# A change to a kernel

A Trainium2 kernel in Tile. Each change is traced through the code before it is run; then its result is given, and at the end why.

## The kernel

This version passes the check below. Parts that the changes do not touch are left out, as marked.

~~~python
from contextlib import ExitStack
import concourse.bass as bass
import concourse.tile as tile
from concourse import mybir
from concourse.masks import make_identity
from concourse._compat import with_exitstack
F32 = mybir.dt.float32
I32 = mybir.dt.int32
U8 = mybir.dt.uint8
AF = mybir.ActivationFunctionType
ALU = mybir.AluOpType
AX = mybir.AxisListType
PSUM = bass.MemoryType.PSUM
P = 128
BN_EPS = 0.001
LN_EPS = 1e-5
SLOPE = 0.2
NEG0 = -1e30
NEG = -9e15 / SLOPE
V_BIAS1, V_GAMMA1, V_BETA1, V_BIAS2, V_GAMMA2, V_BETA2, V_BW, V_A1, V_A2, V_L2, V_L3 = (
    0, 2, 4, 6, 7, 8, 9, 10, 11, 12, 16)
N_VECS = 20
BF16 = mybir.dt.bfloat16
F8 = mybir.dt.float8e4
U32 = mybir.dt.uint32
TINY = 2.0 ** -9
SHIFT = 40.0
LOW, HIGH = 1e-26, 1e36
# ... lines 29 to 42 left out
):
    nc = tc.nc
    B, N, D = x.shape
    assert D == P and N % 512 == 0
    C = N // P
    H = N // 512
    G = C // 4
    const = ctx.enter_context(tc.tile_pool(name="const", bufs=1))
    state = ctx.enter_context(tc.tile_pool(name="state", bufs=1))
    small = ctx.enter_context(tc.tile_pool(name="small", bufs=4))
    ps_big = ctx.enter_context(tc.tile_pool(name="ps_big", bufs=2, space=PSUM))
    ps_tr = ctx.enter_context(tc.tile_pool(name="ps_tr", bufs=2, space=PSUM))
    ps_acc = ctx.enter_context(tc.tile_pool(name="ps_acc", bufs=2, space=PSUM))
    ident = const.tile([P, P], F32, name="ident")
    make_identity(nc, ident)
    vec = const.tile([P, N_VECS], F32, name="vec")
    nc.sync.dma_start(vec, vecs)
    k1_sb = const.tile([P, 2 * D], F32, name="k1_sb")
    nc.sync.dma_start(k1_sb, k1)
    k2_sb = const.tile([P, 2, D], F32, name="k2_sb")
    nc.sync.dma_start(k2_sb, k2.rearrange("(h p) d -> p h d", p=P))
    w1_sb = const.tile([P, D], F32, name="w1_sb")
    nc.sync.dma_start(w1_sb, w1)
    bw_row = const.tile([P, D], F32, name="bw_row")
    nc.sync.dma_start(bw_row, b_w.to_broadcast([P, D]))
    ba_col = const.tile([P, 1], F32, name="ba_col")
    nc.sync.dma_start(ba_col, b_a.to_broadcast([P, 1]))
    a1_rep = const.tile([P, P], F32, name="a1_rep")
    nc.vector.tensor_copy(a1_rep, vec[:, V_A1:V_A1 + 1].to_broadcast([P, P]))
    neg_half = const.tile([P, C], F32, name="neg_half")
    nc.vector.memset(neg_half, -0.5)
    negm = const.tile([P, B * C], F32, name="negm")
    rsum = const.tile([P, B * C], F32, name="rsum")
    stats1 = const.tile([P, 2, B * H, 6], F32, name="stats1")
    stats2 = const.tile([P, B * H, 6], F32, name="stats2")
    hid = [state.tile([P, N], F32, name=f"hid{b}") for b in range(B)]
    def rsqrt(dst, var, eps, n):
        t = small.tile([P, C], F32, name="rs_t")
        nc.gpsimd.tensor_scalar(t[:, :n], var, eps, 1.0, ALU.add, ALU.mult)
        nc.gpsimd.tensor_tensor(dst, t[:, :n], neg_half[:, :n], ALU.pow)
    def transpose_to(dst, src):
        for g in range(G):
            pt = ps_tr.tile([P, 4, P], F32, name="pt")
            for k in range(4):
                c = 4 * g + k
                nc.tensor.transpose(pt[:, k, :], src[:, c * P:(c + 1) * P], ident)
            nc.scalar.copy(dst[:, 4 * g:4 * g + 4, :], pt)
    def batch_norm_affine(scale, shift, stats, bias, gamma, beta):
        mv = small.tile([P, 2], F32, name="bn_mv")
        nc.vector.bn_aggr(mv, stats)
        rstd = small.tile([P, 1], F32, name="bn_rstd")
        rsqrt(rstd, mv[:, 1:2], BN_EPS, 1)
        nc.vector.tensor_mul(scale, rstd, gamma)
        mean = small.tile([P, 1], F32, name="bn_mean")
        nc.vector.tensor_add(mean, mv[:, 0:1], bias)
        off = small.tile([P, 1], F32, name="bn_off")
        nc.vector.tensor_sub(off, bias, mean)
        nc.vector.scalar_tensor_tensor(shift, off, scale, beta, ALU.mult, ALU.add)
    with tc.tile_pool(name="l0", bufs=3) as l0, tc.tile_pool(name="wn", bufs=2) as wnp:
        def masked_logits(b, c, with_max):
            at = l0.tile([P, N], I32, name="at", bufs=4)
            nc.sync.dma_start(at, adjt[b, c * P:(c + 1) * P, :])
            pen = l0.tile([P, N], F32, name="pen", bufs=2)
            nc.vector.tensor_scalar(pen, at, 0.0, NEG0, ALU.is_equal, ALU.mult)
            lg = l0.tile([P, N], F32, name="lg")
            nc.vector.tensor_tensor(lg, at, pen, ALU.add)
            if with_max is not None:
                nc.vector.tensor_reduce(with_max, lg, AX.X, ALU.max)
            return lg
        for b in range(B):
            xn = l0.tile([P, C, D], F32, name="xn", bufs=2)
            nc.sync.dma_start(xn, x[b].rearrange("(c p) d -> p c d", p=P))
            for h in range(H):
                wn = wnp.tile([P, C, 512], F32, name="wn")
                for q in range(4):
                    c = 4 * h + q
                    col = b * C + c
                    mx = small.tile([P, 1], F32, name="mx")
                    lg = masked_logits(b, c, mx)
                    nc.vector.tensor_scalar(negm[:, col:col + 1], mx, -1.0, None, ALU.mult)
                    sm = small.tile([P, 1], F32, name="sm")
                    nc.scalar.activation(lg, lg, AF.Exp, bias=negm[:, col:col + 1], accum_out=sm)
                    rs = small.tile([P, 1], F32, name="rs")
# ... lines 126 to 130 left out
                pz = ps_acc.tile([P, 512], F32, name="pacc")
# ... lines 132 to 135 left out
                pr = ps_big.tile([P, 2, 512], F32, name="pbig")
# ... lines 137 to 140 left out
        scale1 = const.tile([P, 2], F32, name="scale1")
        shift1 = const.tile([P, 2], F32, name="shift1")
# ... lines 143 to 147 left out
        for b in range(B):
            rbn = l0.tile([P, 2, N], F32, name="rbn", bufs=2)
            for h in range(H):
                cols = slice(h * 512, (h + 1) * 512)
                pr = ps_big.tile([P, 2, 512], F32, name="pbig")
# ... lines 153 to 157 left out
            vn = l0.tile([P, C, D], F32, name="vn", bufs=2)
            for g in range(G):
                pv = ps_tr.tile([P, 4, P], F32, name="pt")
# ... lines 161 to 169 left out
            pp = [ps_acc.tile([P, 512], F32, name="pacc") for _ in range(H)]
# ... lines 171 to 181 left out
    zero = const.tile([P, 1], F32, name="zero")
    nc.vector.memset(zero, 0.0)
    scale2 = const.tile([P, 1], F32, name="scale2")
    shift2 = const.tile([P, 1], F32, name="shift2")
    batch_norm_affine(scale2, shift2, stats2.rearrange("p n k -> p (n k)"), zero,
                      vec[:, V_GAMMA2:V_GAMMA2 + 1], vec[:, V_BETA2:V_BETA2 + 1])
    loads = ctx.enter_context(tc.tile_pool(name="loads", bufs=2))
    masks = ctx.enter_context(tc.tile_pool(name="masks", bufs=C))
    rows = ctx.enter_context(tc.tile_pool(name="rows", bufs=2))
    work = ctx.enter_context(tc.tile_pool(name="work", bufs=1))
    class Norm:
        def __init__(self):
            self.res = rows.tile([P, C, D], F32, name="res", bufs=1)
            self.mv = small.tile([P, C, 2], F32, name="ln_mv", bufs=2)
        def collect(self, c):
            st = small.tile([P, 6], F32, name="ln_st")
            nc.vector.bn_stats(st, self.res[:, c, :])
            nc.vector.bn_aggr(self.mv[:, c, :], st)
        def apply(self):
            rstd = small.tile([P, C], F32, name="ln_rstd", bufs=2)
            rsqrt(rstd, self.mv[:, :, 1], LN_EPS, C)
            y = rows.tile([P, C, D], F32, name="xl")
            for c in range(C):
                nc.vector.tensor_scalar(y[:, c, :], self.res[:, c, :], self.mv[:, c, 0:1],
                                        rstd[:, c:c + 1], ALU.subtract, ALU.mult)
            return y
    def residual_of_transposed(src, xin):
        norm = Norm()
        for g in range(G):
            pt = ps_tr.tile([P, 4, P], F32, name="pt")
            for k in range(4):
                c = 4 * g + k
                nc.tensor.transpose(pt[:, k, :], src[:, c * P:(c + 1) * P], ident)
            nc.vector.tensor_add(norm.res[:, 4 * g:4 * g + 4, :], pt, xin[:, 4 * g:4 * g + 4, :])
            for k in range(4):
                norm.collect(4 * g + k)
        return norm.apply()
    def transposed(xl):
        xt = work.tile([P, N], F32, name="xt")
        transpose_to(xt.rearrange("p (c d) -> p c d", d=P), xl.rearrange("p c d -> p (c d)"))
        return xt
    def attention_layer(b, xin):
        xt = transposed(xin)
        ph = ps_big.tile([P, N], F32, name="pbig")
# ... lines 226 to 228 left out
        ht = work.tile([P, N], F32, name="ht")
        nc.scalar.activation(ht, ph, AF.Identity, bias=vec[:, V_BW:V_BW + 1])
        ps1 = ps_big.tile([P, N], F32, name="pbig")
# ... lines 232 to 234 left out
        s1 = work.tile([P, N], F32, name="s1")
        nc.scalar.copy(s1, ps1)
        ps2 = ps_tr.tile([P, 4, P], F32, name="pt")
# ... lines 238 to 240 left out
        s2 = small.tile([P, C], F32, name="s2", bufs=2)
        nc.vector.tensor_scalar(s2, ps2[:, 0, :C], ba_col, None, ALU.add)
        hn = work.tile([P, C, D], F32, name="hn")
        phn = ps_big.tile([P, C, D], F32, name="pbig")
# ... lines 245 to 247 left out
        po = [ps_acc.tile([P, 512], F32, name="pacc") for _ in range(H)]
        for c in range(C):
            at = loads.tile([P, N], I32, name="adjt", bufs=3)
            nc.sync.dma_start(at, adjt[b, c * P:(c + 1) * P, :])
            pen = work.tile([P, N], F32, name="penalty", bufs=2)
            nc.vector.tensor_scalar(pen, at, 0.0, NEG, ALU.is_le, ALU.mult)
            e = work.tile([P, N], F32, name="e", bufs=3)
            nc.vector.scalar_tensor_tensor(e, s1, s2[:, c:c + 1], pen, ALU.add, ALU.add)
            nc.vector.scalar_tensor_tensor(e, e, SLOPE, e, ALU.mult, ALU.max)
            nm = small.tile([P, 1], F32, name="nm")
            nc.vector.tensor_reduce(nm, e, AX.X, ALU.max, negate=True)
            sm = small.tile([P, 1], F32, name="sm")
            nc.scalar.activation(e, e, AF.Exp, bias=nm, accum_out=sm)
            rs = small.tile([P, 1], F32, name="rs")
            nc.vector.reciprocal(rs, sm)
            hs = work.tile([P, D], F32, name="hs", bufs=2)
# ... lines 264 to 267 left out
        ot = work.tile([P, N], F32, name="ht")
# ... lines 269 to 271 left out
    def relation_masks(b):
        ms = []
        for c in range(C):
            an = loads.tile([P, N], I32, name="adjn")
            nc.sync.dma_start(an, adj[b, c * P:(c + 1) * P, :])
            m = masks.tile([P, 4, N], U8, name="mask")
            for k in range(4):
                nc.vector.tensor_scalar(m[:, k, :], an, float(k + 1), None, ALU.is_equal)
            ms.append(m)
        return ms
    def relation_layer(xin, ms, v0):
        xt = transposed(xin)
        hw = []
        for k in range(4):
            t = work.tile([P, N], F32, name="hw", bufs=4)
# ... lines 287 to 289 left out
        def weights(c):
            e = work.tile([P, N], F32, name="e", bufs=3)
            nc.gpsimd.memset(e, NEG)
            for k in range(4):
                ps = ps_big.tile([P, N], F32, name="pbig")
# ... lines 295 to 300 left out
            nm = small.tile([P, 1], F32, name="nm")
            nc.vector.tensor_reduce(nm, e, AX.X, ALU.max, negate=True)
            sm = small.tile([P, 1], F32, name="sm")
            nc.scalar.activation(e, e, AF.Exp, bias=nm, accum_out=sm)
            rs = small.tile([P, 1], F32, name="rs")
            nc.vector.reciprocal(rs, sm)
            return e, rs
        def combine(c, e, rs):
            et = work.tile([P, C, P], F32, name="et", bufs=2)
            transpose_to(et, e)
            po = ps_acc.tile([P, 512], F32, name="pacc")
            for m in range(C):
                nc.tensor.matmul(po[:, :D], et[:, m, :], xin[:, m, :], start=(m == 0),
                                 stop=(m == C - 1))
            nc.vector.scalar_tensor_tensor(norm.res[:, c, :], po[:, :D], rs, xin[:, c, :],
                                           ALU.mult, ALU.add)
            norm.collect(c)
        last = None
# ... lines 319 to 325 left out
    for b in range(B):
        x0 = loads.tile([P, C, D], F32, name="x0")
        nc.sync.dma_start(x0, x[b].rearrange("(c p) d -> p c d", p=P))
        nc.scalar.activation(hid[b], hid[b], AF.Identity, bias=shift2, scale=scale2)
        xl = residual_of_transposed(hid[b], x0)
        xl = attention_layer(b, xl)
        ms = relation_masks(b)
        xl = relation_layer(xl, ms, V_L2)
        xl = relation_layer(xl, ms, V_L3)
        nc.gpsimd.dma_start(out[b].rearrange("(c p) d -> p c d", p=P), xl)
@with_exitstack
def fast_path(ctx, tc, x, adj, adjt, k1, k2, w1, vecs, b_w, b_a, out, bad):
    nc = tc.nc
    B, N, D = x.shape
    C = N // P
    H = N // 512
    G = C // 4
    const = ctx.enter_context(tc.tile_pool(name="fconst", bufs=1))
    small = ctx.enter_context(tc.tile_pool(name="fsmall", bufs=4))
    dram = ctx.enter_context(tc.tile_pool(name="fdram", bufs=1, space=bass.MemoryType.DRAM))
    ps_big = ctx.enter_context(tc.tile_pool(name="fps_big", bufs=2, space=PSUM))
    ps_tr = ctx.enter_context(tc.tile_pool(name="fps_tr", bufs=2, space=PSUM))
    ps_acc = ctx.enter_context(tc.tile_pool(name="fps_acc", bufs=2, space=PSUM))
    ident = const.tile([P, P], F32, name="f_ident")
    make_identity(nc, ident)
    vec = const.tile([P, N_VECS], F32, name="f_vec")
    nc.sync.dma_start(vec, vecs)
    k1_sb = const.tile([P, 2 * D], F32, name="f_k1")
    nc.sync.dma_start(k1_sb, k1)
    k2_sb = const.tile([P, 2, D], F32, name="f_k2")
    nc.sync.dma_start(k2_sb, k2.rearrange("(h p) d -> p h d", p=P))
    w1a = const.tile([P, D + 1], F32, name="f_w1a")
    nc.sync.dma_start(w1a[:, :D], w1)
    bw_row = const.tile([P, D], F32, name="f_bw_row")
    nc.sync.dma_start(bw_row, b_w.to_broadcast([P, D]))
    ba_col = const.tile([P, 1], F32, name="f_ba_col")
    nc.sync.dma_start(ba_col, b_a.to_broadcast([P, 1]))
    neg_half = const.tile([P, C], F32, name="f_neg_half")
    nc.vector.memset(neg_half, -0.5)
    neg_shift = const.tile([P, 1], F32, name="f_neg_shift")
    nc.vector.memset(neg_shift, -SHIFT)
    sq_bias = const.tile([P, 1], F32, name="f_sq_bias")
    nc.vector.memset(sq_bias, -0.5)
    rsum = const.tile([P, B * C], F32, name="f_rsum")
    stats1 = const.tile([P, 2, B * H, 6], F32, name="f_stats1")
    stats2 = const.tile([P, B * H, 6], F32, name="f_stats2")
    sums = const.tile([P, 3, B * C], F32, name="f_sums")
    squares = const.tile([P, B, C], F32, name="f_squares")
    people = dram.tile([B, P, N], F32, name="f_people")
    def rsqrt(dst, var, eps, n):
        t = small.tile([P, C], F32, name="f_rs_t")
        nc.gpsimd.tensor_scalar(t[:, :n], var, eps, 1.0, ALU.add, ALU.mult)
        nc.gpsimd.tensor_tensor(dst, t[:, :n], neg_half[:, :n], ALU.pow)
    def batch_norm_affine(scale, shift, stats, gamma, beta):
        mv = small.tile([P, 2], F32, name="f_bn_mv")
        nc.vector.bn_aggr(mv, stats)
        rstd = small.tile([P, 1], F32, name="f_bn_rstd")
        rsqrt(rstd, mv[:, 1:2], BN_EPS, 1)
        nc.vector.tensor_mul(scale, rstd, gamma)
        off = small.tile([P, 1], F32, name="f_bn_off")
        nc.vector.tensor_mul(off, mv[:, 0:1], scale)
        nc.vector.tensor_sub(shift, beta, off)
    def split3(dst, src, pool):
        rest = pool.tile([P, C, D], F32, name="f_rest")
        nc.scalar.copy(dst[:, :, 0:D], src)
        nc.vector.tensor_sub(rest, src, dst[:, :, 0:D])
        nc.scalar.copy(dst[:, :, D:2 * D], rest)
        nc.vector.tensor_sub(dst[:, :, 2 * D:3 * D], rest, dst[:, :, D:2 * D])
    def load_adj(dst, src, b):
        for q in range(0, C, 2):
            nc.sync.dma_start(dst[:, q:q + 2, :],
                              src[b, q * P:(q + 2) * P, :].rearrange("(c p) n -> p c n", p=P))
    with tc.tile_pool(name="f_l0", bufs=2) as l0, tc.tile_pool(name="f_zt", bufs=1) as ztp:
        zts = [ztp.tile([P, N], F32, name=f"f_zt{b}") for b in range(B)]
        for b in range(B):
            at = l0.tile([P, C, N], I32, name="f_at")
            load_adj(at, adj, b)
            xn = l0.tile([P, C, D], F32, name="f_xn")
            nc.sync.dma_start(xn, x[b].rearrange("(c p) d -> p c d", p=P))
            xs = l0.tile([P, C, 3 * D + 4], BF16, name="f_xs")
            split3(xs, xn, l0)
            nc.gpsimd.memset(xs[:, :, 3 * D:], 1.0)
            a8 = at.bitcast(F8)
            zr = l0.tile([P, C, D], F32, name="f_zr")
            cnt = small.tile([P, C], F32, name="f_cnt")
            for c in range(C):
                junk = l0.tile([P, N], BF16, name="f_junk", bufs=1)
                nc.scalar.activation(junk, at[:, c, :], AF.Square, bias=sq_bias,
                                     accum_out=squares[:, b, c:c + 1])
                pz = ps_acc.tile([P, 512], F32, name="f_pacc")
                for j in range(C):
                    nc.tensor.matmul(pz[:, :3 * D + 1], a8[:, j, c * 512:(c + 1) * 512:4],
                                     xs[:, j, :3 * D + 1], start=(j == 0), stop=(j == C - 1))
                nc.vector.tensor_reduce(
                    zr[:, c, :], pz[:, :3 * D].rearrange("p (k d) -> p d k", k=3), AX.X, ALU.add)
                nc.scalar.copy(cnt[:, c:c + 1], pz[:, 3 * D:3 * D + 1])
            rs = rsum[:, b * C:(b + 1) * C]
            nc.vector.tensor_scalar(cnt, cnt, TINY, None, ALU.max)
            nc.vector.reciprocal(rs, cnt)
            nc.vector.tensor_mul(zr, zr, rs[:, :, None].to_broadcast([P, C, D]))
            for g in range(G):
                pt = ps_tr.tile([P, 4, P], F32, name="f_pt")
                for k in range(4):
                    nc.tensor.transpose(pt[:, k, :], zr[:, 4 * g + k, :], ident)
                nc.scalar.copy(zts[b][:, g * 512:(g + 1) * 512], pt.rearrange("p k d -> p (k d)"))
            for h in range(H):
                pr = ps_big.tile([P, 2, 512], F32, name="f_pbig")
                for s in range(2):
                    nc.tensor.matmul(pr[:, s, :], k1_sb[:, s * P:(s + 1) * P],
                                     zts[b][:, h * 512:(h + 1) * 512], start=True, stop=True)
                    nc.vector.bn_stats(stats1[:, s, b * H + h, :], pr[:, s, :])
        scale1 = const.tile([P, 2], F32, name="f_scale1")
        shift1 = const.tile([P, 2], F32, name="f_shift1")
        pk = ps_tr.tile([P, 4, P], F32, name="f_pt")
        k1t = const.tile([P, 2, P], F32, name="f_k1t")
        for s in range(2):
            nc.tensor.transpose(pk[:, s, :], k1_sb[:, s * P:(s + 1) * P], ident)
        nc.scalar.copy(k1t, pk[:, 0:2, :])
        k2s = const.tile([P, 2, D], F32, name="f_k2s")
        sh_rep = const.tile([P, 2, P], F32, name="f_sh_rep")
        for s in range(2):
            batch_norm_affine(
                scale1[:, s:s + 1], shift1[:, s:s + 1], stats1[:, s].rearrange("p n k -> p (n k)"),
                vec[:, V_GAMMA1 + s:V_GAMMA1 + s + 1], vec[:, V_BETA1 + s:V_BETA1 + s + 1])
            nc.vector.tensor_scalar(k2s[:, s, :], k2_sb[:, s, :], scale1[:, s:s + 1], None, ALU.mult)
            nc.vector.tensor_copy(sh_rep[:, s, :], shift1[:, s:s + 1].to_broadcast([P, P]))
        pm = ps_acc.tile([P, 512], F32, name="f_pacc")
        m = const.tile([P, D], F32, name="f_m")
        for s in range(2):
            nc.tensor.matmul(pm[:, :D], k1t[:, s, :], k2s[:, s, :], start=(s == 0), stop=(s == 1))
        nc.scalar.copy(m, pm[:, :D])
        pc = ps_acc.tile([P, 512], F32, name="f_pacc")
        row = const.tile([P, D], F32, name="f_row")
        for s in range(2):
            nc.tensor.matmul(pc[:, :D], sh_rep[:, s, :], k2_sb[:, s, :], start=(s == 0), stop=(s == 1))
        nc.scalar.copy(row, pc[:, :D])
        for b in range(B):
            at = l0.tile([P, C, N], I32, name="f_at")
            load_adj(at, adjt, b)
            a8 = at.bitcast(F8)
            vn = l0.tile([P, C, D], F32, name="f_xn")
            for g in range(G):
                pv = ps_tr.tile([P, 4, P], F32, name="f_pt")
                for k in range(4):
                    c = 4 * g + k
                    nc.tensor.matmul(pv[:, k, :], zts[b][:, c * P:(c + 1) * P], m,
                                     start=True, stop=True)
                nc.vector.tensor_tensor(vn[:, 4 * g:4 * g + 4, :], pv,
                                        row[:, None, :].to_broadcast([P, 4, D]), ALU.add)
            nc.vector.tensor_mul(
                vn, vn, rsum[:, b * C:(b + 1) * C][:, :, None].to_broadcast([P, C, D]))
            vs = l0.tile([P, C, 3 * D + 4], BF16, name="f_xs")
            split3(vs, vn, l0)
            pp = ps_big.tile([P, H, 512], F32, name="f_pbig")
            for c in range(C):
                for k in range(3):
                    for h in range(H):
                        nc.tensor.matmul(pp[:, h, :], vs[:, c, k * D:(k + 1) * D],
                                         a8[:, c, h * 2048:(h + 1) * 2048:4],
                                         start=(c == 0 and k == 0), stop=(c == C - 1 and k == 2))
            po = l0.tile([P, N], F32, name="f_zr")
            nc.scalar.copy(po, pp.rearrange("p h n -> p (h n)"))
            for h in range(H):
                nc.vector.bn_stats(stats2[:, b * H + h, :], po[:, h * 512:(h + 1) * 512])
            nc.scalar.dma_start(people[b], po)
    scale2 = const.tile([P, 1], F32, name="f_scale2")
    shift2 = const.tile([P, 1], F32, name="f_shift2")
    batch_norm_affine(scale2, shift2, stats2.rearrange("p n k -> p (n k)"),
                      vec[:, V_GAMMA2:V_GAMMA2 + 1], vec[:, V_BETA2:V_BETA2 + 1])
    pw = ps_tr.tile([P, 4, P], F32, name="f_pt")
    nc.tensor.transpose(pw[:, 0, :], w1a[:, :D], ident)
    w1t = const.tile([P, P], F32, name="f_w1t")
    nc.scalar.copy(w1t, pw[:, 0, :])
    reps = const.tile([P, 2, P], F32, name="f_reps")
    nc.vector.tensor_copy(reps[:, 0, :], vec[:, V_A1:V_A1 + 1].to_broadcast([P, P]))
    nc.vector.tensor_copy(reps[:, 1, :], vec[:, V_BW:V_BW + 1].to_broadcast([P, P]))
    a12 = const.tile([P, 1], F32, name="f_a12")
    nc.vector.tensor_add(a12, vec[:, V_A1:V_A1 + 1], vec[:, V_A2:V_A2 + 1])
    pa = ps_acc.tile([P, 512], F32, name="f_pacc")
    nc.tensor.matmul(pa[:, 0:P], w1t, reps[:, 0, :], start=True, stop=True)
    wa1_rep = const.tile([P, P], F32, name="f_wa1_rep")
    nc.scalar.copy(wa1_rep, pa[:, 0:P])
    pb = ps_acc.tile([P, 512], F32, name="f_pacc")
    nc.tensor.matmul(pb[:, 0:1], w1t, vec[:, V_A2:V_A2 + 1], start=True, stop=True)
    nc.scalar.copy(w1a[:, D:D + 1], pb[:, 0:1])
    pd = ps_acc.tile([P, 512], F32, name="f_pacc")
    nc.tensor.matmul(pd[:, 0:1], reps[:, 1, :], a12, start=True, stop=True)
    k0 = const.tile([P, 1], F32, name="f_k0")
    nc.vector.tensor_tensor(k0, pd[:, 0:1], ba_col, ALU.add)
    nc.vector.tensor_scalar(k0, k0, -0.8, None, ALU.mult)
    loads = ctx.enter_context(tc.tile_pool(name="f_loads", bufs=1))
    rows = ctx.enter_context(tc.tile_pool(name="f_rows", bufs=1))
    work = ctx.enter_context(tc.tile_pool(name="f_work", bufs=2))
    mats = ctx.enter_context(tc.tile_pool(name="f_mats", bufs=2 * C))
    xls = [rows.tile([P, C, D + 1], F32, name=f"f_xl{i}") for i in range(4)]
    for t in xls:
        nc.gpsimd.memset(t[:, :, D:D + 1], 1.0)
    def adj_rows(b, c):
        at = loads.tile([P, N], I32, name="f_adjt", bufs=5)
        nc.sync.dma_start(at, adjt[b, c * P:(c + 1) * P, :])
        return at
    class Layer:
        def __init__(self, y):
            self.y = y
            self.res = work.tile([P, C, D], F32, name="f_res")
            self.mv = small.tile([P, C, 2], F32, name="f_ln_mv")
        def collect(self, c):
            st = small.tile([P, 6], F32, name="f_ln_st")
            nc.vector.bn_stats(st, self.res[:, c, :])
            nc.vector.bn_aggr(self.mv[:, c, :], st)
        def norm(self, g):
            four = slice(4 * g, 4 * g + 4)
            rstd = small.tile([P, 4], F32, name="f_ln_rstd")
            rsqrt(rstd, self.mv[:, four, 1], LN_EPS, 4)
            off = small.tile([P, 4], F32, name="f_ln_off")
            nc.vector.scalar_tensor_tensor(off, self.mv[:, four, 0], -1.0, rstd, ALU.mult, ALU.mult)
            for k in range(4):
                c = 4 * g + k
                nc.scalar.activation(self.y[:, c, :D], self.res[:, c, :], AF.Identity,
                                     bias=off[:, k:k + 1], scale=rstd[:, k:k + 1])
    def transposed(xt, xl, g):
        pt = ps_tr.tile([P, 4, P], F32, name="f_pt")
        for k in range(4):
            nc.tensor.transpose(pt[:, k, :], xl[:, 4 * g + k, :D], ident)
        nc.scalar.copy(xt[:, g * 512:(g + 1) * 512], pt.rearrange("p k d -> p (k d)"))
    def first_norm(b, y):
        x0 = loads.tile([P, C, D], F32, name="f_x0")
        nc.sync.dma_start(x0, x[b].rearrange("(c p) d -> p c d", p=P))
        pt_sb = loads.tile([P, N], F32, name="f_pt_sb")
        nc.sync.dma_start(pt_sb, people[b])
        nc.scalar.activation(pt_sb, pt_sb, AF.Identity, bias=shift2, scale=scale2)
        layer = Layer(y)
        for g in range(G):
            four = slice(4 * g, 4 * g + 4)
            pt = ps_tr.tile([P, 4, P], F32, name="f_pt")
            for k in range(4):
                c = 4 * g + k
                nc.tensor.transpose(pt[:, k, :], pt_sb[:, c * P:(c + 1) * P], ident)
            nc.vector.tensor_add(layer.res[:, four, :], pt, x0[:, four, :])
            for k in range(4):
                layer.collect(4 * g + k)
            layer.norm(g)
            yield
    def attention_layer(b, xl, y):
        xt = work.tile([P, N], F32, name="f_xt")
        ps1 = ps_big.tile([P, N], F32, name="f_pbig")
        for g in range(G):
            transposed(xt, xl, g)
            cols = slice(g * 512, (g + 1) * 512)
            nc.tensor.matmul(ps1[:, cols], wa1_rep, xt[:, cols], start=True, stop=True)
        u = work.tile([P, N], F32, name="f_u", bufs=1)
        nc.scalar.activation(u, ps1, AF.Exp)
        u2 = work.tile([P, N], F32, name="f_u2", bufs=1)
        nc.scalar.activation(u2, ps1, AF.Exp, scale=SLOPE)
        yield
        hn = work.tile([P, C, D], F32, name="f_hn", bufs=1)
        r = small.tile([P, C], F32, name="f_r", bufs=2)
        for c0 in range(0, C, 3):
            n = min(3, C - c0)
            ph = ps_tr.tile([P, 4, P], F32, name="f_pt")
# ... lines 586 to 594 left out
        sm = small.tile([P, C], F32, name="f_sm", bufs=2)
        rs = sums[:, 0, b * C:(b + 1) * C]
        hs = work.tile([P, C, D], F32, name="f_hs", bufs=1)
        for c in range(C):
            t = work.tile([P, N], F32, name="f_t")
            nc.vector.scalar_tensor_tensor(t, u2, r[:, c:c + 1], u, ALU.mult, ALU.max)
            e = mats.tile([P, N], F32, name="f_mat")
# ... lines 602 to 610 left out
        layer = Layer(y)
        for c in range(C):
            po = ps_acc.tile([P, 512], F32, name="f_pacc")
# ... lines 614 to 622 left out
    def relation_layer(b, which, xl, a, y):
        xt = work.tile([P, N], F32, name="f_xt")
        hw = work.tile([P, N], F32, name="f_hw")
# ... lines 626 to 629 left out
        pm = []
        for c in range(C):
            ps = ps_big.tile([P, N], F32, name="f_pbig")
# ... lines 633 to 636 left out
            e1 = work.tile([P, N], F32, name="f_t")
            nc.scalar.activation(e1, ps, AF.Exp, bias=neg_shift)
            e2 = work.tile([P, N], F32, name="f_e2")
            nc.scalar.activation(e2, ps, AF.Exp, bias=neg_shift, scale=SLOPE)
            nc.vector.tensor_max(e1, e1, e2)
            m_c = mats.tile([P, N], F32, name="f_mat")
# ... lines 643 to 645 left out
        layer = Layer(y)
        rs = sums[:, which, b * C:(b + 1) * C]
        for c in range(C):
            po = ps_acc.tile([P, 512], F32, name="f_pacc")
# ... lines 650 to 659 left out
    def batch(b):
        ya, yb = xls[2 * (b % 2):2 * (b % 2) + 2]
        yield from first_norm(b, ya)
        yield from attention_layer(b, ya, yb)
        yield from relation_layer(b, 1, yb, vec[:, V_L2:V_L2 + 1], ya)
        yield from relation_layer(b, 2, ya, vec[:, V_L3:V_L3 + 1], yb)
        nc.gpsimd.dma_start(out[b].rearrange("(c p) d -> p c d", p=P), yb[:, :, :D])
    half = (2 + 2 + 2 * C + 2 * (1 + 2 * C)) // 2
    active, started, steps = [], 0, 0
    while active or started < B:
# ... lines 670 to 672 left out
        for g in list(active):
            if next(g, g) is g:
                active.remove(g)
        steps += 1
    n = 3 * B * C
    flat = sums.rearrange("p l n -> p (l n)")
    good = const.tile([P, 2, n], F32, name="f_good")
    nc.vector.tensor_scalar(good[:, 0, :], flat, 1 / HIGH, None, ALU.is_ge)
    nc.vector.tensor_scalar(good[:, 1, :], flat, 1 / LOW, None, ALU.is_le)
    binary = const.tile([P, B * C], F32, name="f_binary")
    nc.vector.tensor_scalar(binary, squares.rearrange("p b c -> p (b c)"), 0.25 * N, None, ALU.is_equal)
    worst = const.tile([P, 2], F32, name="f_worst")
    nc.vector.tensor_reduce(worst[:, 0:1], good.rearrange("p k n -> p (k n)"), AX.X, ALU.min)
    nc.vector.tensor_reduce(worst[:, 1:2], binary, AX.X, ALU.min)
    both = const.tile([P, 1], F32, name="f_both")
    nc.vector.tensor_mul(both, worst[:, 0:1], worst[:, 1:2])
    nc.vector.tensor_scalar(both, both, -1.0, 1.0, ALU.mult, ALU.add)
    ones = const.tile([P, 1], F32, name="f_ones")
    nc.vector.memset(ones, 1.0)
    pf = ps_acc.tile([P, 512], F32, name="f_pacc")
    nc.tensor.matmul(pf[0:1, 0:1], both, ones, start=True, stop=True)
    nc.vector.tensor_copy(bad, pf[0:1, 0:1])
def kernel_body(tc, x, adj, adjt, k1, k2, w1, vecs, b_w, b_a, out):
    nc = tc.nc
    args = (x, adj, adjt, k1, k2, w1, vecs, b_w, b_a, out)
    with tc.tile_pool(name="flag", bufs=1) as flag:
        bad = flag.tile([1, 1], I32, name="bad")
        fast_path(tc, *args, bad)
        seen = nc.values_load(bad[0:1, 0:1], min_val=0, max_val=P)
        with tc.If(seen > 0):
            general_path(tc, *args)
def kernel(x, adj, L0_gnn_kernel_1, L0_gnn_bias_1, L0_gnn_gamma_1, L0_gnn_beta_1, L0_gnn_kernel_2,
           L0_gnn_bias_2, L0_gnn_gamma_2, L0_gnn_beta_2, L1_gnn_W, L1_gnn_b_W, L1_gnn_a1, L1_gnn_a2,
           L1_gnn_b_a, L2_gnn_a_0, L2_gnn_a_1, L2_gnn_a_2, L2_gnn_a_3, L3_gnn_a_0, L3_gnn_a_1,
           L3_gnn_a_2, L3_gnn_a_3):
    import numpy as np
    import concourse.bacc as bacc
    from concourse.bass_utils import run_bass_kernel_spmd
# ... lines 711 to 714 left out
    adj = np.asarray(adj)
# ... lines 716 to 728 left out
    for name, a in laid.items():
        a = np.ascontiguousarray(a)
        arrays[f"in_{name}_dram"] = a
        args.append(nc.dram_tensor(f"in_{name}_dram", a.shape, mybir.dt.from_np(a.dtype),
                                   kind="ExternalInput").ap())
    args.append(nc.dram_tensor("out_0_dram", laid["x"].shape, F32, kind="ExternalOutput").ap())
# ... lines 735 to 739 left out
~~~

## The check

Each version is built for the chip and then run in the instruction-level simulator with its race detector on. The run must end, and the outputs must be finite and agree with the reference within bounds. A version can fail by a data race, a semaphore race, a deadlock, NaN or inf, wrong values, a read of memory that it has not written, or a refusal by the build. The simulator fills memory that was never written with NaN and refuses most reads of bytes that still belong to an earlier tile. Tile gives a tile its slot at its first write; tiles of one tag take their slots in the order in which the code first writes them, while other ready work may be reordered; a deadlock over slots is found when the kernel is built.

## Change 1, to the kernel above

~~~diff
--- before.py
+++ after.py
@@ -343,9 +343,6 @@
     const = ctx.enter_context(tc.tile_pool(name="fconst", bufs=1))
     small = ctx.enter_context(tc.tile_pool(name="fsmall", bufs=4))
     dram = ctx.enter_context(tc.tile_pool(name="fdram", bufs=1, space=bass.MemoryType.DRAM))
-    ps_big = ctx.enter_context(tc.tile_pool(name="fps_big", bufs=2, space=PSUM))
-    ps_tr = ctx.enter_context(tc.tile_pool(name="fps_tr", bufs=2, space=PSUM))
-    ps_acc = ctx.enter_context(tc.tile_pool(name="fps_acc", bufs=2, space=PSUM))
     ident = const.tile([P, P], F32, name="f_ident")
     make_identity(nc, ident)
     vec = const.tile([P, N_VECS], F32, name="f_vec")
@@ -366,9 +363,6 @@
     nc.vector.memset(neg_shift, -SHIFT)
     sq_bias = const.tile([P, 1], F32, name="f_sq_bias")
     nc.vector.memset(sq_bias, -0.5)
-    rsum = const.tile([P, B * C], F32, name="f_rsum")
-    stats1 = const.tile([P, 2, B * H, 6], F32, name="f_stats1")
-    stats2 = const.tile([P, B * H, 6], F32, name="f_stats2")
     sums = const.tile([P, 3, B * C], F32, name="f_sums")
     squares = const.tile([P, B, C], F32, name="f_squares")
     people = dram.tile([B, P, N], F32, name="f_people")
@@ -376,122 +370,178 @@
         t = small.tile([P, C], F32, name="f_rs_t")
         nc.gpsimd.tensor_scalar(t[:, :n], var, eps, 1.0, ALU.add, ALU.mult)
         nc.gpsimd.tensor_tensor(dst, t[:, :n], neg_half[:, :n], ALU.pow)
-    def batch_norm_affine(scale, shift, stats, gamma, beta):
-        mv = small.tile([P, 2], F32, name="f_bn_mv")
-        nc.vector.bn_aggr(mv, stats)
+    srow = const.tile([P, B * C], F32, name="f_srow")
+    ones = const.tile([P, P], F32, name="f_ones")
+    nc.vector.memset(ones, 1.0)
+    grams = const.tile([P, 2, D + 2], F32, name="f_grams")
+    with tc.tile_pool(name="f_l0", bufs=2) as l0, tc.tile_pool(name="f_l0c", bufs=1) as l0c, \
+            tc.tile_pool(name="f_l0p", bufs=6, space=PSUM) as l0p:
+        K = D + 2
+        xss, zss, zfs, yfs = [], [], [], []
+        for i in range(2):
+            xss.append(l0c.tile([P, C, 3, K], BF16, name=f"f_xs{i}"))
+            nc.gpsimd.memset(xss[i][:, :, :, D:], 0.0)
+            nc.gpsimd.memset(xss[i][:, :, 0, D:D + 1], 1.0)
+            zss.append(l0c.tile([P, C, 3, K], BF16, name=f"f_zs{i}"))
+            zfs.append(l0c.tile([P, C, K], F32, name=f"f_zf{i}"))
+            nc.gpsimd.memset(zfs[i][:, :, D:], 0.0)
+            nc.gpsimd.memset(zfs[i][:, :, D:D + 1], 1.0)
+            yfs.append(l0c.tile([P, C, K], F32, name=f"f_yf{i}"))
+            nc.gpsimd.memset(yfs[i][:, :, D:], 1.0)
+        pg = l0p.tile([P, 512], F32, name="f_pgram", bufs=1)
+        nothing = l0c.tile([P, 2 * K], BF16, name="f_nothing")
+        nc.gpsimd.memset(nothing, 0.0)
+        nc.tensor.matmul(pg[:, :2 * K], nothing[:, :P], nothing, start=True, stop=False)
+        def gram(which, t, last):
+            for c in range(C):
+                nc.tensor.matmul(pg[:, which * K:(which + 1) * K], t[:, c, :D], t[:, c, :],
+                                 start=False, stop=last and c == C - 1)
+        def split3(dst, src, n):
+            rest = l0.tile([P, C, D + 1], F32, name="f_rest")
+            nc.scalar.copy(dst[:, :, 0, :n], src)
+            nc.vector.tensor_sub(rest[:, :, :n], src, dst[:, :, 0, :n])
+            nc.scalar.copy(dst[:, :, 1, :n], rest[:, :, :n])
+            nc.vector.tensor_sub(dst[:, :, 2, :n], rest[:, :, :n], dst[:, :, 1, :n])
+        def load_adj(src, b, name):
+            tiles = []
+            for q in range(0, C, 2):
+                t = l0.tile([P, 2, N], I32, name=name, bufs=6)
+                nc.sync.dma_start(t, src[b, q * P:(q + 2) * P, :].rearrange("(c p) n -> p c n", p=P))
+                tiles.append(t)
+            return tiles
+        def product(dst, tiles, moving):
+            for c in range(C):
+                pz = l0p.tile([P, 512], F32, name="f_pz")
+                for j in range(C):
+                    a8 = tiles[j // 2].bitcast(F8)
+                    nc.tensor.matmul(
+                        pz[:, :3 * K], a8[:, j % 2, c * 512:(c + 1) * 512:4],
+                        moving[:, j].rearrange("p k d -> p (k d)"), start=(j == 0), stop=(j == C - 1))
+                nc.vector.tensor_reduce(
+                    dst[:, c, :D + 1], pz[:, :3 * K].rearrange("p (k d) -> p d k", k=3)[:, :D + 1, :],
+                    AX.X, ALU.add)
+        def region(b):
+            at = load_adj(adj, b, "f_at")
+            xn = l0.tile([P, C, D], F32, name="f_xn")
+            nc.sync.dma_start(xn, x[b].rearrange("(c p) d -> p c d", p=P))
+            xs, zs, zf = xss[b % 2], zss[b % 2], zfs[b % 2]
+            split3(xs, xn, D)
+            zr = l0.tile([P, C, D + 1], F32, name="f_zr", bufs=1)
+            for c in range(C):
+                junk = l0.tile([P, N], BF16, name="f_junk", bufs=1)
+                nc.scalar.activation(junk, at[c // 2][:, c % 2, :], AF.Square, bias=sq_bias,
+                                     accum_out=squares[:, b, c:c + 1])
+            product(zr, at, xs)
+            cnt = small.tile([P, C], F32, name="f_cnt")
+            nc.vector.tensor_scalar(cnt, zr[:, :, D], TINY, None, ALU.max)
+            zw = l0.tile([P, C, D + 1], F32, name="f_zw", bufs=1)
+            rs = zw[:, :, D]
+            nc.vector.reciprocal(rs, cnt)
+            rsb = zw[:, :, D:D + 1].to_broadcast([P, C, D])
+            nc.vector.tensor_mul(zf[:, :, :D], zr[:, :, :D], rsb)
+            nc.vector.tensor_mul(zw[:, :, :D], zf[:, :, :D], rsb)
+            split3(zs, zw, D + 1)
+            return zf, zs
+        def spread(b, zf, zs):
+            tiles = load_adj(adjt, b, "f_att")
+            yf = yfs[b % 2]
+            product(yf, tiles, zs)
+            nc.gpsimd.tensor_copy(srow[:, b * C:(b + 1) * C], yf[:, :, D])
+            nc.scalar.dma_start(people[b].rearrange("p (c d) -> p c d", d=D), yf[:, :, :D])
+            gram(0, zf, b == B - 1)
+            return yf
+        held, yf = None, None
+        for b in range(B + 1):
+            now = region(b) if b < B else None
+            if yf is not None:
+                gram(1, yf, False)
+            yf = spread(b - 1, *held) if b else None
+            held = now
+        gram(1, yf, True)
+        nc.scalar.copy(grams, pg[:, :2 * K].rearrange("p (k d) -> p k d", k=2))
+    ps_big = ctx.enter_context(tc.tile_pool(name="fps_big", bufs=2, space=PSUM))
+    ps_tr = ctx.enter_context(tc.tile_pool(name="fps_tr", bufs=2, space=PSUM))
+    ps_acc = ctx.enter_context(tc.tile_pool(name="fps_acc", bufs=2, space=PSUM))
+    total = 1.0 / (B * N)
+    def affine(scale, shift, mean, square, gamma, beta):
+        var = small.tile([P, 1], F32, name="f_bn_var")
+        nc.vector.tensor_mul(var, mean, mean)
+        nc.vector.tensor_sub(var, square, var)
         rstd = small.tile([P, 1], F32, name="f_bn_rstd")
-        rsqrt(rstd, mv[:, 1:2], BN_EPS, 1)
+        rsqrt(rstd, var, BN_EPS, 1)
         nc.vector.tensor_mul(scale, rstd, gamma)
         off = small.tile([P, 1], F32, name="f_bn_off")
-        nc.vector.tensor_mul(off, mv[:, 0:1], scale)
+        nc.vector.tensor_mul(off, mean, scale)
         nc.vector.tensor_sub(shift, beta, off)
-    def split3(dst, src, pool):
-        rest = pool.tile([P, C, D], F32, name="f_rest")
-        nc.scalar.copy(dst[:, :, 0:D], src)
-        nc.vector.tensor_sub(rest, src, dst[:, :, 0:D])
-        nc.scalar.copy(dst[:, :, D:2 * D], rest)
-        nc.vector.tensor_sub(dst[:, :, 2 * D:3 * D], rest, dst[:, :, D:2 * D])
-    def load_adj(dst, src, b):
-        for q in range(0, C, 2):
-            nc.sync.dma_start(dst[:, q:q + 2, :],
-                              src[b, q * P:(q + 2) * P, :].rearrange("(c p) n -> p c n", p=P))
-    with tc.tile_pool(name="f_l0", bufs=2) as l0, tc.tile_pool(name="f_zt", bufs=1) as ztp:
-        zts = [ztp.tile([P, N], F32, name=f"f_zt{b}") for b in range(B)]
-        for b in range(B):
-            at = l0.tile([P, C, N], I32, name="f_at")
-            load_adj(at, adj, b)
-            xn = l0.tile([P, C, D], F32, name="f_xn")
-            nc.sync.dma_start(xn, x[b].rearrange("(c p) d -> p c d", p=P))
-            xs = l0.tile([P, C, 3 * D + 4], BF16, name="f_xs")
-            split3(xs, xn, l0)
-            nc.gpsimd.memset(xs[:, :, 3 * D:], 1.0)
-            a8 = at.bitcast(F8)
-            zr = l0.tile([P, C, D], F32, name="f_zr")
-            cnt = small.tile([P, C], F32, name="f_cnt")
-            for c in range(C):
-                junk = l0.tile([P, N], BF16, name="f_junk", bufs=1)
-                nc.scalar.activation(junk, at[:, c, :], AF.Square, bias=sq_bias,
-                                     accum_out=squares[:, b, c:c + 1])
-                pz = ps_acc.tile([P, 512], F32, name="f_pacc")
-                for j in range(C):
-                    nc.tensor.matmul(pz[:, :3 * D + 1], a8[:, j, c * 512:(c + 1) * 512:4],
-                                     xs[:, j, :3 * D + 1], start=(j == 0), stop=(j == C - 1))
-                nc.vector.tensor_reduce(
-                    zr[:, c, :], pz[:, :3 * D].rearrange("p (k d) -> p d k", k=3), AX.X, ALU.add)
-                nc.scalar.copy(cnt[:, c:c + 1], pz[:, 3 * D:3 * D + 1])
-            rs = rsum[:, b * C:(b + 1) * C]
-            nc.vector.tensor_scalar(cnt, cnt, TINY, None, ALU.max)
-            nc.vector.reciprocal(rs, cnt)
-            nc.vector.tensor_mul(zr, zr, rs[:, :, None].to_broadcast([P, C, D]))
-            for g in range(G):
-                pt = ps_tr.tile([P, 4, P], F32, name="f_pt")
-                for k in range(4):
-                    nc.tensor.transpose(pt[:, k, :], zr[:, 4 * g + k, :], ident)
-                nc.scalar.copy(zts[b][:, g * 512:(g + 1) * 512], pt.rearrange("p k d -> p (k d)"))
-            for h in range(H):
-                pr = ps_big.tile([P, 2, 512], F32, name="f_pbig")
-                for s in range(2):
-                    nc.tensor.matmul(pr[:, s, :], k1_sb[:, s * P:(s + 1) * P],
-                                     zts[b][:, h * 512:(h + 1) * 512], start=True, stop=True)
-                    nc.vector.bn_stats(stats1[:, s, b * H + h, :], pr[:, s, :])
-        scale1 = const.tile([P, 2], F32, name="f_scale1")
-        shift1 = const.tile([P, 2], F32, name="f_shift1")
-        pk = ps_tr.tile([P, 4, P], F32, name="f_pt")
-        k1t = const.tile([P, 2, P], F32, name="f_k1t")
-        for s in range(2):
-            nc.tensor.transpose(pk[:, s, :], k1_sb[:, s * P:(s + 1) * P], ident)
-        nc.scalar.copy(k1t, pk[:, 0:2, :])
-        k2s = const.tile([P, 2, D], F32, name="f_k2s")
-        sh_rep = const.tile([P, 2, P], F32, name="f_sh_rep")
-        for s in range(2):
-            batch_norm_affine(
-                scale1[:, s:s + 1], shift1[:, s:s + 1], stats1[:, s].rearrange("p n k -> p (n k)"),
-                vec[:, V_GAMMA1 + s:V_GAMMA1 + s + 1], vec[:, V_BETA1 + s:V_BETA1 + s + 1])
-            nc.vector.tensor_scalar(k2s[:, s, :], k2_sb[:, s, :], scale1[:, s:s + 1], None, ALU.mult)
-            nc.vector.tensor_copy(sh_rep[:, s, :], shift1[:, s:s + 1].to_broadcast([P, P]))
-        pm = ps_acc.tile([P, 512], F32, name="f_pacc")
-        m = const.tile([P, D], F32, name="f_m")
-        for s in range(2):
-            nc.tensor.matmul(pm[:, :D], k1t[:, s, :], k2s[:, s, :], start=(s == 0), stop=(s == 1))
-        nc.scalar.copy(m, pm[:, :D])
-        pc = ps_acc.tile([P, 512], F32, name="f_pacc")
-        row = const.tile([P, D], F32, name="f_row")
-        for s in range(2):
-            nc.tensor.matmul(pc[:, :D], sh_rep[:, s, :], k2_sb[:, s, :], start=(s == 0), stop=(s == 1))
-        nc.scalar.copy(row, pc[:, :D])
-        for b in range(B):
-            at = l0.tile([P, C, N], I32, name="f_at")
-            load_adj(at, adjt, b)
-            a8 = at.bitcast(F8)
-            vn = l0.tile([P, C, D], F32, name="f_xn")
-            for g in range(G):
-                pv = ps_tr.tile([P, 4, P], F32, name="f_pt")
-                for k in range(4):
-                    c = 4 * g + k
-                    nc.tensor.matmul(pv[:, k, :], zts[b][:, c * P:(c + 1) * P], m,
-                                     start=True, stop=True)
-                nc.vector.tensor_tensor(vn[:, 4 * g:4 * g + 4, :], pv,
-                                        row[:, None, :].to_broadcast([P, 4, D]), ALU.add)
-            nc.vector.tensor_mul(
-                vn, vn, rsum[:, b * C:(b + 1) * C][:, :, None].to_broadcast([P, C, D]))
-            vs = l0.tile([P, C, 3 * D + 4], BF16, name="f_xs")
-            split3(vs, vn, l0)
-            pp = ps_big.tile([P, H, 512], F32, name="f_pbig")
-            for c in range(C):
-                for k in range(3):
-                    for h in range(H):
-                        nc.tensor.matmul(pp[:, h, :], vs[:, c, k * D:(k + 1) * D],
-                                         a8[:, c, h * 2048:(h + 1) * 2048:4],
-                                         start=(c == 0 and k == 0), stop=(c == C - 1 and k == 2))
-            po = l0.tile([P, N], F32, name="f_zr")
-            nc.scalar.copy(po, pp.rearrange("p h n -> p (h n)"))
-            for h in range(H):
-                nc.vector.bn_stats(stats2[:, b * H + h, :], po[:, h * 512:(h + 1) * 512])
-            nc.scalar.dma_start(people[b], po)
+    def on_columns(name, *pairs):
+        pt = ps_acc.tile([P, 512], F32, name="f_pacc")
+        for i, (lhs, rhs) in enumerate(pairs):
+            nc.tensor.matmul(pt[:, 0:1], lhs, rhs, start=(i == 0), stop=(i == len(pairs) - 1))
+        dst = small.tile([P, 1], F32, name=name)
+        nc.vector.tensor_copy(dst, pt[:, 0:1])
+        return dst
+    def on_rows(name, col):
+        rep = small.tile([P, P], F32, name="f_rep")
+        nc.vector.tensor_copy(rep, col.to_broadcast([P, P]))
+        pt = ps_acc.tile([P, 512], F32, name="f_pacc")
+        nc.tensor.matmul(pt[:, :P], rep, ident, start=True, stop=True)
+        dst = const.tile([P, P], F32, name=name)
+        nc.scalar.copy(dst, pt[:, :P])
+        return dst
+    nc.vector.tensor_scalar(grams, grams, total, None, ALU.mult)
+    pt1 = ps_acc.tile([P, 512], F32, name="f_pacc")
+    nc.tensor.matmul(pt1[:, :2 * D], grams[:, 0, :D], k1_sb, start=True, stop=True)
+    kk = const.tile([P, 2 * D], F32, name="f_kk")
+    nc.vector.tensor_tensor(kk, pt1[:, :2 * D], k1_sb, ALU.mult)
+    k1t = const.tile([P, 2, P], F32, name="f_k1t")
+    pk = ps_tr.tile([P, 4, P], F32, name="f_pt")
+    for s in range(2):
+        nc.tensor.transpose(pk[:, s, :], k1_sb[:, s * P:(s + 1) * P], ident)
+    nc.scalar.copy(k1t, pk[:, 0:2, :])
+    scale1 = const.tile([P, 2], F32, name="f_scale1")
+    shift1 = const.tile([P, 2], F32, name="f_shift1")
+    k2s = const.tile([P, 2, D], F32, name="f_k2s")
+    for s in range(2):
+        half = slice(s * P, (s + 1) * P)
+        mean = on_columns("f_mean", (k1_sb[:, half], grams[:, 0, D:D + 1]))
+        square = on_columns("f_square", (kk[:, half], ones[:, 0:1]))
+        affine(scale1[:, s:s + 1], shift1[:, s:s + 1], mean, square,
+               vec[:, V_GAMMA1 + s:V_GAMMA1 + s + 1], vec[:, V_BETA1 + s:V_BETA1 + s + 1])
+        nc.vector.tensor_scalar(k2s[:, s, :], k2_sb[:, s, :], scale1[:, s:s + 1], None, ALU.mult)
+    pm = ps_acc.tile([P, 512], F32, name="f_pacc")
+    m = const.tile([P, D], F32, name="f_m")
+    for s in range(2):
+        nc.tensor.matmul(pm[:, :D], k1t[:, s, :], k2s[:, s, :], start=(s == 0), stop=(s == 1))
+    nc.scalar.copy(m, pm[:, :D])
+    row = on_columns("f_row", *((k2_sb[:, s, :], shift1[:, s:s + 1]) for s in range(2)))
+    s2 = small.tile([P, B * C], F32, name="f_s2", bufs=1)
+    ssum = small.tile([P, 2], F32, name="f_ssum")
+    nc.vector.tensor_mul(s2, srow, srow)
+    nc.vector.tensor_reduce(ssum[:, 0:1], srow, AX.X, ALU.add)
+    nc.vector.tensor_reduce(ssum[:, 1:2], s2, AX.X, ALU.add)
+    pss = ps_acc.tile([P, 512], F32, name="f_pacc")
+    nc.tensor.matmul(pss[:, 0:2], ones, ssum, start=True, stop=True)
+    sall = small.tile([P, 2], F32, name="f_sall")
+    nc.vector.tensor_scalar(sall, pss[:, 0:2], total, None, ALU.mult)
+    pt2 = ps_acc.tile([P, 512], F32, name="f_pacc")
+    nc.tensor.matmul(pt2[:, :D], grams[:, 1, :D], m, start=True, stop=True)
+    mm = const.tile([P, D], F32, name="f_mm")
+    nc.vector.tensor_tensor(mm, pt2[:, :D], m, ALU.mult)
+    mean = on_columns("f_mean", (m, grams[:, 1, D + 1:D + 2]))
+    cross = on_columns("f_cross", (m, grams[:, 1, D:D + 1]))
+    square = on_columns("f_square", (mm, ones[:, 0:1]))
+    nc.vector.scalar_tensor_tensor(mean, row, sall[:, 0:1], mean, ALU.mult, ALU.add)
+    nc.vector.tensor_scalar(cross, cross, 2.0, None, ALU.mult)
+    nc.vector.scalar_tensor_tensor(cross, row, sall[:, 1:2], cross, ALU.mult, ALU.add)
+    nc.vector.scalar_tensor_tensor(square, row, cross, square, ALU.mult, ALU.add)
     scale2 = const.tile([P, 1], F32, name="f_scale2")
     shift2 = const.tile([P, 1], F32, name="f_shift2")
-    batch_norm_affine(scale2, shift2, stats2.rearrange("p n k -> p (n k)"),
-                      vec[:, V_GAMMA2:V_GAMMA2 + 1], vec[:, V_BETA2:V_BETA2 + 1])
+    affine(scale2, shift2, mean, square, vec[:, V_GAMMA2:V_GAMMA2 + 1], vec[:, V_BETA2:V_BETA2 + 1])
+    nc.vector.tensor_mul(row, row, scale2)
+    scale2_rows = on_rows("f_scale2_rows", scale2)
+    shift2_rows = on_rows("f_shift2_rows", shift2)
+    row_rows = on_rows("f_row_rows", row)
+    nc.vector.tensor_mul(m, m, scale2_rows)
     pw = ps_tr.tile([P, 4, P], F32, name="f_pt")
     nc.tensor.transpose(pw[:, 0, :], w1a[:, :D], ident)
     w1t = const.tile([P, P], F32, name="f_w1t")
@@ -551,17 +601,24 @@
     def first_norm(b, y):
         x0 = loads.tile([P, C, D], F32, name="f_x0")
         nc.sync.dma_start(x0, x[b].rearrange("(c p) d -> p c d", p=P))
-        pt_sb = loads.tile([P, N], F32, name="f_pt_sb")
-        nc.sync.dma_start(pt_sb, people[b])
-        nc.scalar.activation(pt_sb, pt_sb, AF.Identity, bias=shift2, scale=scale2)
+        yn = loads.tile([P, C, D], F32, name="f_yn")
+        nc.sync.dma_start(yn, people[b].rearrange("p (c d) -> p c d", d=D))
+        base = loads.tile([P, C, D], F32, name="f_base")
+        nc.gpsimd.tensor_tensor(
+            base, srow[:, b * C:(b + 1) * C][:, :, None].to_broadcast([P, C, D]),
+            row_rows[:, None, :].to_broadcast([P, C, D]), ALU.mult)
+        nc.gpsimd.tensor_tensor(base, base, shift2_rows[:, None, :].to_broadcast([P, C, D]), ALU.add)
+        nc.gpsimd.tensor_tensor(base, base, x0, ALU.add)
+        yt = work.tile([P, N], F32, name="f_xt")
         layer = Layer(y)
         for g in range(G):
             four = slice(4 * g, 4 * g + 4)
+            transposed(yt, yn, g)
             pt = ps_tr.tile([P, 4, P], F32, name="f_pt")
             for k in range(4):
                 c = 4 * g + k
-                nc.tensor.transpose(pt[:, k, :], pt_sb[:, c * P:(c + 1) * P], ident)
-            nc.vector.tensor_add(layer.res[:, four, :], pt, x0[:, four, :])
+                nc.tensor.matmul(pt[:, k, :], yt[:, c * P:(c + 1) * P], m, start=True, stop=True)
+            nc.vector.tensor_add(layer.res[:, four, :], pt, base[:, four, :])
             for k in range(4):
                 layer.collect(4 * g + k)
             layer.norm(g)
@@ -687,10 +744,8 @@
     both = const.tile([P, 1], F32, name="f_both")
     nc.vector.tensor_mul(both, worst[:, 0:1], worst[:, 1:2])
     nc.vector.tensor_scalar(both, both, -1.0, 1.0, ALU.mult, ALU.add)
-    ones = const.tile([P, 1], F32, name="f_ones")
-    nc.vector.memset(ones, 1.0)
     pf = ps_acc.tile([P, 512], F32, name="f_pacc")
-    nc.tensor.matmul(pf[0:1, 0:1], both, ones, start=True, stop=True)
+    nc.tensor.matmul(pf[0:1, 0:1], both, ones[:, 0:1], start=True, stop=True)
     nc.vector.tensor_copy(bad, pf[0:1, 0:1])
 def kernel_body(tc, x, adj, adjt, k1, k2, w1, vecs, b_w, b_a, out):
     nc = tc.nc
~~~

### Trace

1. Hunks in order.
   - PSUM pools `fps_big`, `fps_tr` and `fps_acc` move below the first phase.
   - `rsum`, `stats1` and `stats2` go. `f_srow`, a `[P, P]` `ones` and `f_grams` arrive.
   - The first phase is rewritten with pools `f_l0`, `f_l0c` and `f_l0p` (`f_pz` bufs=6, `f_pgram` bufs=1). It has persistent pairs `xss`, `zss`, `zfs`, `yfs` and the functions `gram`, `split3`, `load_adj`, `product`, `region`, `spread`.
   - The batch-norm statistics come from Gram matrices through `affine`, `on_columns` and `on_rows`; `m` and `row` absorb `scale2`.
   - `first_norm` reads `f_yn`, builds `f_base`, takes `yt` from tag `f_xt`, and multiplies by `m`.
   - The late `ones` is replaced by `ones[:, 0:1]`.

2. PSUM. In the first phase `f_pz` tiles are 512 fp32, one bank each, six slots; `pg` is one more: 7 of 8 banks. `pz[:, :3 * K]` with K = 130 is 390 fp32, and `pg[:, :2 * K]` is 260 fp32, so each is within a bank. After the `with` ends, the three moved pools need 2x2 + 2 + 2 = 8 banks at N = 1024. Do they overlap the first phase? They are opened after `nc.scalar.copy(grams, ...)`, outside the block, so the banks are free for reuse and Tile orders the reuse. Closed.

3. The accumulation in `pg`. Two groups share one bank, which the Trainium skill (PSUM page) warns about when both set the first flag. Here only `nc.tensor.matmul(pg[:, :2 * K], nothing[:, :P], nothing, start=True, stop=False)` sets it. It writes zeros over all 260 columns and sets their bits; every `gram` matmul has `start=False` and adds. The first `gram` is in `spread(0, ...)`, after that instruction on TensorE. `grams` is copied after `gram(1, yf, True)`. `nothing` is fully memset before. Closed.

4. Loop order, B batches. Trip b=0: `region(0)`, no spread. Trip 1: `region(1)` writes pair 1, `spread(0)` reads pair 0. Trip 2: `region(2)` rewrites pair 0 after the code's reads of it by `spread(0)`; `gram(1, yf)` reads `yfs[0]`, then `spread(1)` writes `yfs[1]`. Last trip b=B: no region, `gram(1)` of batch B-2, `spread(B-1)` with `gram(0, zf, True)`, then `gram(1, yf, True)`. Each batch enters each Gram once, and Tile tracks the reuse of the pairs. Closed.

5. Adjacency tiles. With C = 8, `load_adj` makes four `[P, 2, N]` tiles of 6 slots, all read by the same batch's `product` (and those of `f_at` by the Square activation). Trip 1's third tile onward waits on batch 0's reads, which do not depend on batch 1. No cycle. The bitcast slice `a8[:, j % 2, c * 512:(c + 1) * 512:4]` gives 128 low bytes of columns 128c to 128c+127. Closed.

6. Who writes each column that is read, taken per buffer with D = 128, K = 130.
   - `xs`: `memset(xss[i][:, :, :, D:], 0.0)` covers columns 128 and 129 of all three parts; column 128 of part 0 becomes 1.0; `split3(xs, xn, D)` writes 0 to 127 of each part. All 390 columns are written.
   - `zf`: columns 128 and 129 memset to 1 and 0, `tensor_mul` writes 0 to 127. Complete for `t[:, c, :]`.
   - `yf`: column 129 stays at the memset 1.0; `product` writes `dst[:, c, :D + 1]`, 0 to 128. Complete.
   - `zw`: `reciprocal` writes column 128, `tensor_mul` writes 0 to 127; the tile is 129 wide. Complete.
   - `zs`: the only creation line is `zss.append(l0c.tile([P, C, 3, K], BF16, name=f"f_zs{i}"))`, and the next line goes on to `zfs`. No memset names `zss`.

7. Does `split3(zs, zw, D + 1)` fill `zs`? With n = 129 it writes `dst[:, :, 0, :n]`, `dst[:, :, 1, :n]` and `dst[:, :, 2, :n]`: columns 0 to 128 of each part. Column 129 of each of the three parts is left, for all 8 chunks of both buffers. Nothing else in the diff writes `zs`.

8. Is column 129 read? `spread(0, ...)` calls `product(yf, tiles, zs)`, whose moving operand is `moving[:, j].rearrange("p k d -> p (k d)")`, the full 390 elements, into `pz[:, :3 * K]`. For j = 0, flat elements 129, 259 and 389 are columns 129 of parts 0, 1, 2. They are unwritten. The same occurs for every c and j, and in every batch, since nothing fills the column later.
   Does slicing hide it? `tensor_reduce` takes `[:, :D + 1, :]`, so PSUM columns 129, 259 and 389 are dropped and the final numbers would not contain them. The TensorE read itself still takes in bytes that were never written, which hold the simulator's NaN. The check lists such a read as a failure on its own. This is on a static path, in the first `spread`, on every schedule.

9. Remaining arithmetic. `kk = (G k1) * k1` summed over partitions is the second moment; `mean` uses `grams[:, 0, D:D + 1]`, the column weighted by the ones in `zf`. For layer two, column D of Gram 1 is the sum of s*y and column D+1 the sum of y, matching `cross` and `mean`. `square` becomes row*(row*S2 + 2*cross) + m'Gm. Consistent. TINY cancels: `cnt` carries 2^-9 and `zr` too, and y carries 2^-9 times rs, as in the old product.

10. `first_norm`. `f_yn` is read after `people` is written through Tile's tracked DRAM tile. `yt` takes `f_xt`, 2 slots; its last use precedes the same batch's attention `xt`, so each batch has one such tile live in the printed lines. GpSimd operands `srow`, `row_rows`, `shift2_rows` and `x0` are in SBUF, as the Trainium skill (PSUM page) demands of that engine. VectorE additions take one PSUM input, `pt`. Parts of `attention_layer` and `relation_layer` are left out and not relied on.

11. Space in the first phase at N = 1024: two adjacency tags 6 x 8 KiB each give 96 KiB; the other `f_l0` and `f_l0c` tiles add roughly 70 KiB; constants are about twenty. That is below the roughly 208 KiB.

12. Weighing. Pool, accumulation, loop and operand checks closed. One fault stands: the matmul in `product` reads column 129 of the `zs` parts, which no line writes. It is certain on every schedule and is met in the first `spread`. The NaN results stay in discarded PSUM columns, so wrong outputs are not the first symptom; a refusal at the unwritten read is. Forecast: the version fails by a read of memory never written.

Verdict before the run: it reads memory that it has not written, or goes out of bounds (chance of passing: 9 in 100).

### Result

The version read memory that it had not written, or went out of bounds.

~~~text
RuntimeError: Attempt to read data for sbuf tensor f_zs0_109 (id: 23) accessed memory that's partially uninitialized
~~~

## Trying a fix

Steps 6 to 8 found this fault: f_zs0 in the message is the first tile of `zss`, whose column 129 of each part `product` streams unwritten. A repair must write that column once per buffer, beside the fills of `xss` and `zfs`, since later trips never touch it.

~~~diff
--- before.py
+++ after.py
@@ -384,4 +384,5 @@
             nc.gpsimd.memset(xss[i][:, :, 0, D:D + 1], 1.0)
             zss.append(l0c.tile([P, C, 3, K], BF16, name=f"f_zs{i}"))
+            nc.gpsimd.memset(zss[i][:, :, :, D + 1:], 0.0)
             zfs.append(l0c.tile([P, C, K], F32, name=f"f_zf{i}"))
             nc.gpsimd.memset(zfs[i][:, :, D:], 0.0)
~~~

The memset covers column 129 of three parts in eight chunks, and `split3` fills columns 0 to 128, so all 390 moving elements are written. It adds no tile and no space, and the zeros reach only discarded PSUM columns. The remaining risk is a second fault hidden behind the first: the Gram statistics or the matmuls of `first_norm`, neither of which this run reached with certainty. Chance of passing: 85 in 100.

The patched version stopped with an error in the simulator.

~~~text
RuntimeError: I-3786: start=False matmul into f_pgram_126 outside an open accumulation group in that PSUM bank (none started, already stopped, or the data belongs to another group): missing start=True?
~~~

### A second try, on top of the first

The first cause was right: the read of `f_zs0` is gone, and a fault it hid now shows. The message refuses a `start=False` matmul into `f_pgram`, the tile `pg`, outside an open group in its bank; I-3786 is its instruction number. Only one matmul opens `pg`, over 260 columns, but two close it. On the last trip, `gram(0, zf, b == B - 1)` sets `stop` on columns 0 to 129, and `gram(1, yf, True)` then adds to columns 130 to 259 with `start=False`; the likely refusal is there. Step 3 counted the opening only. Both Grams need one close after all their additions. A `stop` on either alone rests on the order of matmuls in disjoint columns, so a zero matmul over all 260 closes both.

~~~diff
--- before.py
+++ after.py
@@ -450,5 +450,5 @@
             nc.gpsimd.tensor_copy(srow[:, b * C:(b + 1) * C], yf[:, :, D])
             nc.scalar.dma_start(people[b].rearrange("p (c d) -> p c d", d=D), yf[:, :, :D])
-            gram(0, zf, b == B - 1)
+            gram(0, zf, False)
             return yf
         held, yf = None, None
@@ -459,5 +459,6 @@
             yf = spread(b - 1, *held) if b else None
             held = now
-        gram(1, yf, True)
+        gram(1, yf, False)
+        nc.tensor.matmul(pg[:, :2 * K], nothing[:, :P], nothing, start=False, stop=True)
         nc.scalar.copy(grams, pg[:, :2 * K].rearrange("p (k d) -> p k d", k=2))
     ps_big = ctx.enter_context(tc.tile_pool(name="fps_big", bufs=2, space=PSUM))
~~~

Every `gram` call now leaves the group open. The closing matmul overlaps both column ranges, so it follows all their writes and precedes the copy to `grams`; it adds zero and takes no new space. The risk is that the message arose at an earlier addition than supposed, or that the statistics or `first_norm` hold a third fault. The single opening and single close make the first of these unlikely. Chance of passing: 79 in 100.

The patched version passed the check.

The patched version passed the check and was not run on a chip. Run two bears out the first patch by itself: the refused read is gone. The last run bears out the close of `pg`, but its two hunks were tested only together, and which `gram` matmul was I-3786 stays inferred. Together the two patches cure both refusals, give up no part of the change and leave `last` always False. The first try said that a repair must write column 129; by the code, a moving operand cut to `moving[:, j, :, :D + 1]` would also avoid that read, but no run tried it. The printed lines show no other place to mend.

## Why change 1 failed

For the first fault, the check's rule decides: an ordinary matmul such as this one may not read bytes that no instruction has written, even where the result is dropped. Before the change `xs[:, :, 3 * D:]` was memset, and `vs` was read only in written slices.

The second fault has another rule, taken from the second message: in the simulator a matmul issued like those of `gram`, with `start=False`, must fall inside an open accumulation group of its bank, and such a matmul with `stop=True` closes that group. Where two sums of such matmuls share one opening in a bank, no `stop` may therefore close it before the last addition to either. Before the change each group ran from its own `start` to its own `stop`.

On a chip neither fault would change the outputs by the code. By the Trainium skill's matmul page, `lhsT.T @ rhs`, a moving column reaches only its own output column, and `[:, :D + 1, :]` drops those. Its PSUM page says the last flag has no observable effect, so the bits set by the opening matmul stay set and `gram` would still add.

The trace in hindsight. Steps 6 to 8 decided the first failure and hold. Steps 3 and 12 were wrong to close the accumulation in `pg`: step 3 examined the `start` flags and quoted the opening `stop=False`, but did not follow `last` through the calls that step 4 lists in order. There `gram(0, zf, True)` comes before `gram(1, yf, True)`, which was enough to see the early close.

Recounted: 390 and 260 fp32 in a 512-element bank, six plus one banks, four adjacency tiles against six slots, and 96 KiB for two tags all hold at N = 1024. That N, and C = 8, are assumed in steps 2, 5, 7 and 11; the shape is not printed. The first failing run settled neither the statistics of step 9 nor the reuse in step 10; the patched version keeps those lines unchanged and passed.

To carry over. When a change pads a tile's width and a matmul reads the padded tile flat, compare each writer's slice with the operand read, part by part and for every sibling buffer passed to the same function, even where the padded outputs are later dropped. Where two sums share one opening in a PSUM bank, follow the `stop` flags in the order of the calls as well as the `start` flags.
